# A change to a kernel

A Trainium2 kernel in Tile for eight cores. Each change is traced through the code before it is run; then its result is given, and at the end why.

## The inputs

The reference program's inputs, by name, type and shape, before any split over the cores:

~~~text
x: bfloat16 [4, 384, 64, 64]
L0_conv_ln_w: bfloat16 [384]
L0_conv_ln_b: bfloat16 [384]
L0_conv_in_proj_w: bfloat16 [1536, 384]
L0_conv_conv_w: bfloat16 [768, 1, 4]
L0_conv_conv_b: bfloat16 [768]
L0_conv_x_proj_w: bfloat16 [56, 768]
L0_conv_dt_w: bfloat16 [768, 24]
L0_conv_dt_b: bfloat16 [768]
L0_conv_A_log: bfloat16 [768, 16]
L0_conv_D: bfloat16 [768]
L0_conv_out_proj_w: bfloat16 [384, 768]
L1_conv_w_qkv: bfloat16 [1152, 384]
L1_conv_b_qkv: bfloat16 [1152]
L1_conv_w_proj: bfloat16 [384, 384]
L1_conv_b_proj: bfloat16 [384]
L1_conv_rel_bias: bfloat16 [12, 7, 7]
~~~

## The kernel

This version passes the check below.

~~~python
from concourse import mybir
import concourse.bass as bass
from concourse.masks import make_identity
BF = mybir.dt.bfloat16
F32 = mybir.dt.float32
ALU = mybir.AluOpType
AF = mybir.ActivationFunctionType
AX = mybir.AxisListType
T = 512
NCH = 8
NS = 16
EPS = 1e-5
NEG = -1.0e30
def input_shard_spec():
    return {
        "x": (("core_a", "core_b"), None, None, None),
        "L0_conv_conv_w": ("hbm", None, None),
        "L0_conv_conv_b": ("hbm",),
        "L0_conv_x_proj_w": (None, "hbm"),
        "L0_conv_dt_w": ("hbm", None),
        "L0_conv_dt_b": ("hbm",),
        "L0_conv_A_log": ("hbm", None),
        "L0_conv_D": ("hbm",),
        "L0_conv_out_proj_w": (None, "hbm"),
    }
def kernel(tc, ins, outs):
    nc = tc.nc
    out = outs[0]
    V, S, G, PE = nc.vector, nc.scalar, nc.gpsimd, nc.tensor
    pid = nc.partition_id()
    half = pid % 2
    partner = (pid // 2) * 2 + 1 - pid % 2
    RG = [list(range(8))]
    x = ins["x"]
    nc_allow = nc.allow_low_precision(reason="bf16 operands as in the reference inputs")
    nc_allow.__enter__()
    xd_dram = [nc.dram_tensor(f"xd_dram{k}", [8, 80, T], BF) for k in range(NCH)]
    cc_dram = [nc.dram_tensor(f"cc_dram{k}", [16, T], BF) for k in range(NCH)]
    po_dram = [nc.dram_tensor(f"po_dram{k}", [8, 128, 3, T], BF) for k in range(NCH)]
    bias_dram = nc.dram_tensor("bias_dram", [128, 12 * 14 * 22], BF)
    with tc.sbuf_pool(name="const", bufs=1) as cp, tc.sbuf_pool(name="big", bufs=1) as bigp:
        ident = cp.tile([128, 128], BF, name="ident")
        make_identity(nc, ident[:])
        ones = cp.tile([128, 128], BF, name="ones")
        V.memset(ones[:], 1.0)
        epsb = cp.tile([128, 1], F32, name="epsb")
        V.memset(epsb[:], EPS)
        mhalf = cp.tile([128, 1], F32, name="mhalf")
        V.memset(mhalf[:], -0.5)
        R = bigp.tile([128, 3, 70, 70], BF, name="R")
        for ct in range(3):
            nc.sync.dma_start(
                out=R[:, ct, 3:67, 3:67],
                in_=x[0, ct * 128 : (ct + 1) * 128, :, :],
            )
        Gs = cp.tile([128, 3, 384], F32, name="Gs")
        wqT = cp.tile([128, 3, 1152], BF, name="wqT")
        wpT = cp.tile([128, 3, 384], BF, name="wpT")
        bqkv = cp.tile([128, 9], F32, name="bqkv")
        bproj = cp.tile([128, 3], F32, name="bproj")
        WT = cp.tile([128, 3, 768], BF, name="WT")
        wbias = cp.tile([128, 6], F32, name="wbias")
        cwd = cp.tile([128, 3, 4, 128], BF, name="cwd")
        Dd = cp.tile([128, 3, 128], BF, name="Dd")
        An = cp.tile([128, 3, NS], F32, name="An")
        cb = cp.tile([128, 3], F32, name="cb")
        dtb = cp.tile([128, 3], F32, name="dtb")
        xpT = cp.tile([128, 3, 80], BF, name="xpT")
        dtT = cp.tile([24, 384], BF, name="dtT")
        opT = cp.tile([128, 3, 384], BF, name="opT")
        so1 = cp.tile([128, 3, 2], F32, name="so1")
        so2 = cp.tile([128, 3, 2], F32, name="so2")
        xsum = cp.tile([128, 3, NCH], F32, name="xsum")
        xsq = cp.tile([128, 3, NCH], F32, name="xsq")
        carry = cp.tile([128, NS, 3], F32, name="carry")
        def finish_stats(sp, pp, mean_e2, so):
            for m in range(3):
                ps = pp.tile([128, 512], F32, tag="misc", name="gst")
                for k in range(3):
                    PE.matmul(ps[:, 0:2], lhsT=Gs[:, k, m * 128 : (m + 1) * 128], rhs=mean_e2[:, k, :],
                              start=(k == 0), stop=(k == 2))
                g = sp.tile([128, 2], F32, tag="gstat", name="gstat")
                V.tensor_copy(g[:], ps[:, 0:2])
                v = sp.tile([128, 1], F32, tag="gvar", name="gvar")
                V.tensor_tensor(out=v[:], in0=g[:, 0:1], in1=g[:, 0:1], op=ALU.mult)
                V.tensor_tensor(out=v[:], in0=g[:, 1:2], in1=v[:], op=ALU.subtract)
                V.tensor_scalar(out=v[:], in0=v[:], scalar1=EPS, scalar2=None, op0=ALU.add)
                G.tensor_tensor(out=so[:, m, 0:1], in0=v[:], in1=mhalf[:], op=ALU.pow)
                V.scalar_tensor_tensor(out=so[:, m, 1:2], in0=g[:, 0:1], scalar=-1.0, in1=so[:, m, 0:1],
                                       op0=ALU.mult, op1=ALU.mult)
        with tc.sbuf_pool(name="prep", bufs=1) as wp, tc.psum_pool(name="prepps", bufs=2) as pp:
            M = wp.tile([32, 384], F32, name="M")
            G.memset(M[:], 1.0)
            G.affine_select(out=M[:], in_=M[:], pattern=[[1, 384]], compare_op=ALU.is_ge, fill=0.0, base=0,
                            channel_multiplier=-12)
            G.affine_select(out=M[:], in_=M[:], pattern=[[-1, 384]], compare_op=ALU.is_ge, fill=0.0, base=11,
                            channel_multiplier=12)
            for k in range(3):
                ps = pp.tile([128, 512], F32, tag="misc", name="psG")
                PE.matmul(ps[:, 0:384], lhsT=M[:, k * 128 : (k + 1) * 128], rhs=M[:, :], start=True, stop=True)
                V.tensor_scalar(out=Gs[:, k, :], in0=ps[:, 0:384], scalar1=1.0 / 12.0, scalar2=None, op0=ALU.mult)
            def vec3(name, src, n=3):
                t = wp.tile([128, n], BF, name=name + "_bf")
                nc.scalar.dma_start(out=t[:], in_=src.rearrange("(t p) -> p t", p=128))
                return t
            lnw = vec3("lnw", ins["L0_conv_ln_w"])
            lnb = vec3("lnb", ins["L0_conv_ln_b"])
            t = vec3("cb", ins["L0_conv_conv_b"]); V.tensor_copy(cb[:], t[:])
            t = vec3("dtb", ins["L0_conv_dt_b"]); V.tensor_copy(dtb[:], t[:])
            Dv = vec3("Dv", ins["L0_conv_D"])
            Dvf = wp.tile([128, 3], F32, name="Dvf"); V.tensor_copy(Dvf[:], Dv[:])
            t = vec3("bqkv", ins["L1_conv_b_qkv"], 9); V.tensor_copy(bqkv[:], t[:])
            t = vec3("bproj", ins["L1_conv_b_proj"]); V.tensor_copy(bproj[:], t[:])
            lnwf = wp.tile([128, 3], F32, name="lnwf"); V.tensor_copy(lnwf[:], lnw[:])
            cw = wp.tile([128, 3, 4], BF, name="cw")
            nc.scalar.dma_start(out=cw[:], in_=ins["L0_conv_conv_w"].rearrange("(t p) o k -> p t (o k)", p=128))
            cwf = wp.tile([128, 3, 4], F32, name="cwf"); V.tensor_copy(cwf[:], cw[:])
            al = wp.tile([128, 3, NS], BF, name="al")
            nc.scalar.dma_start(out=al[:], in_=ins["L0_conv_A_log"].rearrange("(t p) n -> p t n", p=128))
            S.activation(out=An[:], in_=al[:], func=AF.Exp)
            V.tensor_scalar(out=An[:], in0=An[:], scalar1=-1.0, scalar2=None, op0=ALU.mult)
            wrow = wp.tile([128, 2, 3, 384], BF, name="wrow")
            wsrc = ins["L0_conv_in_proj_w"].rearrange("(j hh t p) c -> hh p j t c", j=2, hh=2, p=128)
            for j in range(2):
                nc.sync.dma_start(out=wrow[:, j], in_=wsrc[bass.ds(half, 1), :, j].rearrange("o p t c -> (o p) t c"))
            WTr = wp.tile([128, 3, 768], BF, name="WTr")
            for k in range(3):
                ps = pp.tile([128, 768], BF, tag="tr", name="psT")
                for i in range(6):
                    PE.transpose(ps[:, i * 128 : (i + 1) * 128], wrow[:, i // 3, i % 3, k * 128 : (k + 1) * 128], ident[:])
                S.copy(out=WTr[:, k, :], in_=ps[:])
                V.tensor_scalar(out=WT[:, k, :], in0=ps[:], scalar1=lnwf[:, k : k + 1], scalar2=None, op0=ALU.mult)
            psb = pp.tile([128, 512], F32, tag="misc", name="psb")
            for i in range(6):
                for k in range(3):
                    PE.matmul(psb[:, i : i + 1], lhsT=WTr[:, k, i * 128 : (i + 1) * 128], rhs=lnb[:, k : k + 1],
                              start=(k == 0), stop=(k == 2))
            V.tensor_copy(wbias[:], psb[:, 0:6])
            for hf in range(2):
                ps = pp.tile([128, 512], F32, tag="misc", name="pscm")
                for k in range(3):
                    PE.matmul(ps[:, 0:384], lhsT=ones[:], rhs=WT[:, k, hf * 384 : (hf + 1) * 384],
                              start=(k == 0), stop=(k == 2))
                cm = wp.tile([128, 384], F32, tag="cm", name="cm")
                V.tensor_copy(cm[:], ps[:, 0:384])
                for k in range(3):
                    V.scalar_tensor_tensor(out=WT[:, k, hf * 384 : (hf + 1) * 384], in0=cm[:], scalar=-1.0 / 384.0,
                                           in1=WT[:, k, hf * 384 : (hf + 1) * 384], op0=ALU.mult, op1=ALU.add)
            for dt in range(3):
                for k in range(4):
                    V.tensor_scalar(out=cwd[:, dt, k, :], in0=ident[:], scalar1=cwf[:, dt, k : k + 1], scalar2=None,
                                    op0=ALU.mult)
                V.tensor_scalar(out=Dd[:, dt, :], in0=ident[:], scalar1=Dvf[:, dt : dt + 1], scalar2=None, op0=ALU.mult)
            xprow = wp.tile([56, 384], BF, name="xprow")
            nc.scalar.dma_start(out=xprow[:], in_=ins["L0_conv_x_proj_w"][:, :])
            V.memset(xpT[:], 0.0)
            ps = pp.tile([128, 768], BF, tag="tr", name="psT2")
            for dt in range(3):
                PE.transpose(ps[:, dt * 64 : dt * 64 + 56], xprow[:, dt * 128 : (dt + 1) * 128], ident[0:56, 0:56])
            for dt in range(3):
                V.tensor_copy(xpT[:, dt, 0:24], ps[:, dt * 64 : dt * 64 + 24])
                V.tensor_copy(xpT[:, dt, 32:48], ps[:, dt * 64 + 24 : dt * 64 + 40])
                V.tensor_copy(xpT[:, dt, 64:80], ps[:, dt * 64 + 40 : dt * 64 + 56])
            dtrow = wp.tile([128, 3, 24], BF, name="dtrow")
            nc.scalar.dma_start(out=dtrow[:], in_=ins["L0_conv_dt_w"].rearrange("(t p) r -> p t r", p=128))
            ps = pp.tile([128, 768], BF, tag="tr", name="psT3")
            for dt in range(3):
                PE.transpose(ps[0:24, dt * 128 : (dt + 1) * 128], dtrow[:, dt, :], ident[:])
            V.tensor_copy(dtT[:], ps[0:24, 0:384])
            oprow = wp.tile([128, 3, 384], BF, name="oprow")
            nc.scalar.dma_start(out=oprow[:], in_=ins["L0_conv_out_proj_w"].rearrange("(t p) d -> p t d", p=128))
            qrow = wp.tile([128, 9, 384], BF, name="qrow")
            nc.scalar.dma_start(out=qrow[:], in_=ins["L1_conv_w_qkv"].rearrange("(t p) c -> p t c", p=128))
            prow = wp.tile([128, 3, 384], BF, name="prow")
            nc.scalar.dma_start(out=prow[:], in_=ins["L1_conv_w_proj"].rearrange("(t p) c -> p t c", p=128))
            me1 = wp.tile([128, 3, 2], F32, name="me1")
            for ct in range(3):
                st = wp.tile([128, 8, 6], F32, tag="bst", name="bst")
                for q in range(8):
                    xs = wp.tile([128, 512], BF, tag="xs", bufs=3, name="xs")
                    G.tensor_copy(xs[:].rearrange("p (a b) -> p a b", b=64), R[:, ct, 3 + q * 8 : 11 + q * 8, 3:67])
                    V.bn_stats(out=st[:, q, :], in_=xs[:])
                mv = wp.tile([128, 2], F32, tag="mv", name="mv")
                V.bn_aggr(out=mv[:], in_=st[:])
                V.tensor_copy(me1[:, ct, 0:1], mv[:, 0:1])
                V.scalar_tensor_tensor(out=me1[:, ct, 1:2], in0=mv[:, 0:1], scalar=mv[:, 0:1], in1=mv[:, 1:2],
                                       op0=ALU.mult, op1=ALU.add)
            finish_stats(wp, pp, me1, so1)
            for k in range(3):
                ps = pp.tile([128, 768], BF, tag="tr", name="psT4")
                for i in range(3):
                    PE.transpose(ps[:, i * 128 : (i + 1) * 128], oprow[:, i, k * 128 : (k + 1) * 128], ident[:])
                S.copy(out=opT[:, k, :], in_=ps[:, 0:384])
                for hf in range(2):
                    n = 5 if hf == 0 else 4
                    ps = pp.tile([128, 768], BF, tag="tr", name="psT5")
                    for i in range(n):
                        PE.transpose(ps[:, i * 128 : (i + 1) * 128], qrow[:, hf * 5 + i, k * 128 : (k + 1) * 128], ident[:])
                    S.copy(out=wqT[:, k, hf * 640 : hf * 640 + n * 128], in_=ps[:, 0 : n * 128])
                ps = pp.tile([128, 768], BF, tag="tr", name="psT6")
                for i in range(3):
                    PE.transpose(ps[:, i * 128 : (i + 1) * 128], prow[:, i, k * 128 : (k + 1) * 128], ident[:])
                S.copy(out=wpT[:, k, :], in_=ps[:, 0:384])
            negt = wp.tile([128, 12 * 14 * 22], BF, name="negt")
            G.memset(negt[:], NEG)
            nc.scalar.dma_start(out=bias_dram[:, :], in_=negt[:])
            ROW = 12 * 14 * 22
            flat = bias_dram[:, :].flatten()
            rb = ins["L1_conv_rel_bias"]
            for qi in range(8):
                for hd in range(12):
                    off = qi * (16 * ROW + 22) + hd * 308
                    dst = bass.AP(tensor=flat.tensor, offset=flat.offset + off,
                                  ap=[[ROW + 1, 16], [22, 7], [1, 7]])
                    nc.sync.dma_start(out=dst, in_=rb[hd].unsqueeze(0).to_broadcast([16, 7, 7]))
        with (
            tc.sbuf_pool(name="m2", bufs=2) as p2,
            tc.sbuf_pool(name="m3", bufs=3) as p3,
            tc.sbuf_pool(name="m4", bufs=4) as p4,
            tc.psum_pool(name="psy", bufs=1) as psy,
            tc.psum_pool(name="psb", bufs=3) as psbp,
            tc.psum_pool(name="psm", bufs=2) as psm,
        ):
            st = [dict() for _ in range(NCH)]
            def pre1(k):
                d = st[k]
                xr = R[:, :, 3 + 8 * k : 11 + 8 * k, 3:67]
                g = p2.tile([128, 3, T], BF, tag="g", name="g")
                sq = p2.tile([128, 3, T], BF, tag="sq", name="sq")
                for ct in range(3):
                    V.tensor_scalar(out=g[:, ct, :].rearrange("p (a b) -> p a b", b=64), in0=xr[:, ct],
                                    scalar1=so1[:, ct, 0:1], scalar2=so1[:, ct, 1:2], op0=ALU.mult, op1=ALU.add)
                S.activation(out=sq[:], in_=g[:], func=AF.Square)
                ps1 = psm.tile([128, T], F32, tag="m", name="ps1")
                for ct in range(3):
                    PE.matmul(ps1[:], lhsT=ones[:], rhs=g[:, ct, :], start=(ct == 0), stop=(ct == 2))
                m2 = p2.tile([128, T], F32, tag="m2", name="m2")
                S.activation(out=m2[:], in_=ps1[:], func=AF.Square, scale=1.0 / 384.0)
                ps2 = psm.tile([128, T], F32, tag="m", name="ps2")
                for ct in range(3):
                    PE.matmul(ps2[:], lhsT=ones[:], rhs=sq[:, ct, :], start=(ct == 0), stop=(ct == 2))
                var = p2.tile([128, T], F32, tag="var", name="var")
                V.scalar_tensor_tensor(out=var[:], in0=ps2[:], scalar=1.0 / 384.0, in1=m2[:], op0=ALU.mult,
                                       op1=ALU.subtract)
                rstd = p2.tile([128, T], BF, tag="rstd", name="rstd")
                S.activation(out=var[:], in_=var[:], func=AF.Ln, bias=epsb[:])
                S.activation(out=rstd[:], in_=var[:], func=AF.Exp, scale=-0.5)
                V.tensor_tensor(out=g[:], in0=g[:], in1=rstd[:].unsqueeze(1).to_broadcast([128, 3, T]), op=ALU.mult)
                xb = p2.tile([128, 3, T + 3], BF, tag="xb", name="xb")
                d["xb"] = xb
                if k == 0:
                    G.memset(xb[:, :, 0:3], 0.0)
                else:
                    G.tensor_copy(xb[:, :, 0:3], st[k - 1]["xb"][:, :, T : T + 3])
                for i in range(3):
                    ps = psm.tile([128, T], F32, tag="m", name="psx")
                    for ct in range(3):
                        PE.matmul(ps[:], lhsT=WT[:, ct, i * 128 : (i + 1) * 128], rhs=g[:, ct, :], start=(ct == 0),
                                  stop=(ct == 2))
                    S.activation(out=xb[:, i, 3 : T + 3], in_=ps[:], func=AF.Identity, bias=wbias[:, i : i + 1])
                xc = p2.tile([128, 3, T], BF, tag="xc", name="xc")
                d["xc"] = xc
                for i in range(3):
                    ps = psm.tile([128, T], F32, tag="m", name="psc")
                    for kk in range(4):
                        PE.matmul(ps[:], lhsT=cwd[:, i, kk, :], rhs=xb[:, i, kk : kk + T], start=(kk == 0), stop=(kk == 3))
                    S.activation(out=xc[:, i, :], in_=ps[:], func=AF.Silu, bias=cb[:, i : i + 1])
                zs = p2.tile([128, 3, T], BF, tag="zs", name="zs")
                d["zs"] = zs
                for i in range(3):
                    ps = psm.tile([128, T], F32, tag="m", name="psz")
                    for ct in range(3):
                        PE.matmul(ps[:], lhsT=WT[:, ct, 384 + i * 128 : 384 + (i + 1) * 128], rhs=g[:, ct, :],
                                  start=(ct == 0), stop=(ct == 2))
                    S.activation(out=zs[:, i, :], in_=ps[:], func=AF.Silu, bias=wbias[:, 3 + i : 4 + i])
                ps = psm.tile([128, T], F32, tag="m", name="psd")
                for i in range(3):
                    PE.matmul(ps[0:80, :], lhsT=xpT[:, i, :], rhs=xc[:, i, :], start=(i == 0), stop=(i == 2))
                xd = p2.tile([80, T], BF, tag="xd", name="xd")
                d["xd"] = xd
                S.copy(out=xd[:], in_=ps[0:80, :])
                with tc.collective(replica_groups=RG, shared_outs=[xd_dram[k][:, :, :]], sems=1) as c:
                    inc = c.remote_dma_broadcast_einops(xd_dram[k][:, :, :], xd[:], remote_sem=c.sems[0],
                                                        repeat="R p f -> S R p f")
                    c.wait_inc(c.sems[0], inc, acquire=[xd_dram[k][:, :, :]])
            def pre2(k):
                d = st[k]
                xdp = p2.tile([80, T], BF, tag="xdp", name="xdp")
                nc.sync.dma_start(out=xdp[:], in_=xd_dram[k][bass.ds(partner, 1)].rearrange("o p f -> (o p) f"))
                xs = p2.tile([80, T], BF, tag="xs", name="xs")
                V.tensor_tensor(out=xs[:], in0=d["xd"][:], in1=xdp[:], op=ALU.add)
                nc.sync.dma_start(out=cc_dram[k][:, :], in_=xs[64:80, :])
                Cb = p2.tile([128, NS, T], BF, tag="Cb", name="Cb")
                d["Cb"] = Cb
                nc.sync.dma_start(out=Cb[:], in_=cc_dram[k][:, :].unsqueeze(0).to_broadcast([128, NS, T]))
                dtt = p2.tile([128, 3, T], BF, tag="dt", name="dtt")
                d["dt"] = dtt
                for i in range(3):
                    ps = psm.tile([128, T], F32, tag="m", name="psdt")
                    PE.matmul(ps[:], lhsT=dtT[:, i * 128 : (i + 1) * 128], rhs=xs[0:24, :], start=True, stop=True)
                    S.activation(out=dtt[:, i, :], in_=ps[:], func=AF.Softplus, bias=dtb[:, i : i + 1])
                psB = psm.tile([128, 4, NS], BF, tag="m", name="psB")
                for b in range(4):
                    PE.transpose(psB[:, b, :], xs[32:48, b * 128 : (b + 1) * 128], ident[32:48, 32:48])
                BT = p2.tile([128, 4, NS], F32, tag="BT", name="BT")
                d["BT"] = BT
                V.tensor_copy(BT[:], psB[:])
                u = p2.tile([128, 3, T], BF, tag="u", name="u")
                V.tensor_tensor(out=u[:], in0=dtt[:], in1=d["xc"][:], op=ALU.mult)
                uT = p2.tile([128, 4, 384], BF, tag="uT", name="uT")
                d["uT"] = uT
                for b in range(4):
                    ps = psm.tile([128, 384], BF, tag="m", name="psu")
                    for i in range(3):
                        PE.transpose(ps[:, i * 128 : (i + 1) * 128], u[:, i, b * 128 : (b + 1) * 128], ident[:])
                    S.copy(out=uT[:, b, :], in_=ps[:])
            def diag(k, n):
                d = st[k]
                dg = p4.tile([128, 4, 128], BF, tag="dg", bufs=6, name="dg")
                if n % 4 == 3:
                    for b in range(4):
                        S.mul(out=dg[:, b, :], in_=ident[:], mul=d["BT"][:, b, n : n + 1])
                else:
                    G.affine_select(out=dg[:], in_=d["BT"][:, :, n : n + 1].to_broadcast([128, 4, 128]),
                                    pattern=[[0, 4], [-1, 128]], compare_op=ALU.is_equal, fill=0.0, base=0,
                                    channel_multiplier=1)
                return dg
            def scan(k, hooks):
                d = st[k]
                y = [psy.tile([128, T], F32, tag=f"y{i}", name=f"y{i}") for i in range(3)]
                for i in range(3):
                    PE.matmul(y[i][:], lhsT=Dd[:, i, :], rhs=d["xc"][:, i, :], start=True, stop=False)
                for n in range(NS):
                    dg = diag(k, n)
                    h = p3.tile([128, 3, T], BF, tag="h", name="h")
                    for i in range(3):
                        dA = p4.tile([128, T], BF, tag="dA", bufs=6, name="dA")
                        S.activation(out=dA[:], in_=d["dt"][:, i, :], func=AF.Exp, scale=An[:, i, n : n + 1])
                        b_ps = psbp.tile([128, T], F32, tag="b", name="b_ps")
                        for b in range(4):
                            PE.matmul(b_ps[:, b * 128 : (b + 1) * 128], lhsT=d["uT"][:, b, i * 128 : (i + 1) * 128],
                                      rhs=dg[:, b, :], start=True, stop=True)
                        V.tensor_tensor_scan(out=h[:, i, :], data0=dA[:], data1=b_ps[:],
                                             initial=0.0 if k == 0 else carry[:, n, i : i + 1], op0=ALU.mult, op1=ALU.add)
                    hC = p3.tile([128, 3, T], BF, tag="hC", name="hC")
                    G.tensor_tensor(out=hC[:], in0=h[:], in1=d["Cb"][:, n, :].unsqueeze(1).to_broadcast([128, 3, T]),
                                    op=ALU.mult)
                    if k < NCH - 1:
                        G.tensor_copy(carry[:, n, :], h[:, :, T - 1])
                    for i in range(3):
                        PE.matmul(y[i][:], lhsT=ident[:], rhs=hC[:, i, :], start=False, stop=(n == NS - 1))
                    if n in hooks:
                        hooks[n]()
                yz = p2.tile([128, 3, T], BF, tag="yz", name="yz")
                d["yz"] = yz
                for i in range(3):
                    V.tensor_tensor(out=yz[:, i, :], in0=y[i][:], in1=d["zs"][:, i, :], op=ALU.mult)
            def post1(k):
                d = st[k]
                own = p2.tile([128, 3, T], BF, tag="own", name="own")
                d["own"] = own
                for c in range(3):
                    ps = psm.tile([128, T], F32, tag="m", name="pso")
                    for i in range(3):
                        PE.matmul(ps[:], lhsT=opT[:, i, c * 128 : (c + 1) * 128], rhs=d["yz"][:, i, :], start=(i == 0),
                                  stop=(i == 2))
                    S.copy(out=own[:, c, :], in_=ps[:])
                with tc.collective(replica_groups=RG, shared_outs=[po_dram[k][:, :, :, :]], sems=1) as c:
                    inc = c.remote_dma_broadcast_einops(po_dram[k][:, :, :, :], own[:], remote_sem=c.sems[0],
                                                        repeat="R p t f -> S R p t f")
                    c.wait_inc(c.sems[0], inc, acquire=[po_dram[k][:, :, :, :]])
            def post2(k):
                d = st[k]
                pt = p2.tile([128, 3, T], BF, tag="pt", name="pt")
                nc.sync.dma_start(out=pt[:], in_=po_dram[k][bass.ds(partner, 1)].rearrange("o p t f -> (o p) t f"))
                for c in range(3):
                    xr = R[:, c, 3 + 8 * k : 11 + 8 * k, 3:67]
                    ps = psm.tile([128, T], F32, tag="m", name="psr")
                    PE.matmul(ps[:], lhsT=ident[:], rhs=d["own"][:, c, :], start=True, stop=False)
                    PE.matmul(ps[:], lhsT=ident[:], rhs=xr, start=False, stop=False)
                    PE.matmul(ps[:], lhsT=ident[:], rhs=pt[:, c, :], start=False, stop=True)
                    S.activation(out=xr, in_=ps[:].rearrange("p (a b) -> p a b", b=64), func=AF.Identity,
                                 accum_out=xsum[:, c, k : k + 1])
                    jk = p2.tile([128, T], BF, tag="jk", name="jk")
                    S.activation(out=jk[:], in_=ps[:], func=AF.Square, accum_out=xsq[:, c, k : k + 1])
                rows = R[:, :, 3 + 8 * k : 11 + 8 * k, :]
                for c in range(3):
                    G.tensor_copy(rows[:, c, :, 0:3], rows[:, c, :, 3:4].to_broadcast([128, 8, 3]))
                    G.tensor_copy(rows[:, c, :, 67:70], rows[:, c, :, 66:67].to_broadcast([128, 8, 3]))
            pre1(0)
            pre2(0)
            for k in range(NCH):
                hooks = {}
                if k > 0:
                    hooks[1] = lambda k=k: post1(k - 1)
                    hooks[10] = lambda k=k: post2(k - 1)
                if k + 1 < NCH:
                    hooks[3] = lambda k=k: pre1(k + 1)
                    hooks[8] = lambda k=k: pre2(k + 1)
                scan(k, hooks)
            post1(NCH - 1)
            post2(NCH - 1)
        with (
            tc.sbuf_pool(name="a1", bufs=1) as a1,
            tc.sbuf_pool(name="a2", bufs=2) as a2,
            tc.sbuf_pool(name="a3", bufs=3) as a3,
            tc.psum_pool(name="pS", bufs=3) as pS,
            tc.psum_pool(name="pT", bufs=2) as pT,
            tc.psum_pool(name="pO", bufs=1) as pO,
            tc.psum_pool(name="pM", bufs=2) as pM,
        ):
            bm = a1.tile([128, 12, 308], BF, name="bm")
            nc.sync.dma_start(out=bm[:], in_=bias_dram[:, :].rearrange("p (h k) -> p h k", h=12))
            for c in range(3):
                G.tensor_copy(R[:, c, 0:3, :], R[:, c, 3:4, :].to_broadcast([128, 3, 70]))
                G.tensor_copy(R[:, c, 67:70, :], R[:, c, 66:67, :].to_broadcast([128, 3, 70]))
            me2 = a1.tile([128, 3, 2], F32, name="me2")
            V.tensor_reduce(out=me2[:, :, 0], in_=xsum[:], axis=AX.X, op=ALU.add)
            V.tensor_reduce(out=me2[:, :, 1], in_=xsq[:], axis=AX.X, op=ALU.add)
            V.tensor_scalar(out=me2[:], in0=me2[:], scalar1=1.0 / 4096.0, scalar2=None, op0=ALU.mult)
            finish_stats(a1, _Tagged(pM, "m"), me2, so2)
            xp = a1.tile([128, 3, 38, 70], BF, name="xp")
            for c in range(3):
                V.tensor_copy(xp[:, c], R[:, c, bass.ds(half * 32, 38), :])
            wqs = a1.tile([128, 3, 1152], BF, name="wqs")
            for k in range(3):
                V.tensor_scalar(out=wqs[:, k, :], in0=wqT[:, k, :], scalar1=so2[:, k, 0:1], scalar2=None, op0=ALU.mult)
            o2b = a1.tile([128, 3], BF, name="o2b")
            V.tensor_copy(o2b[:], so2[:, :, 1])
            psq = pM.tile([128, 512], F32, tag="m", name="psq")
            for i in range(9):
                for k in range(3):
                    PE.matmul(psq[:, i : i + 1], lhsT=wqT[:, k, i * 128 : (i + 1) * 128], rhs=o2b[:, k : k + 1],
                              start=(k == 0), stop=(k == 2))
            bq = a1.tile([128, 9], F32, name="bq")
            V.tensor_tensor(out=bq[:], in0=psq[:, 0:9], in1=bqkv[:], op=ALU.add)
            SC = 32.0 ** -0.5
            V.tensor_scalar(out=bq[:, 0:3], in0=bq[:, 0:3], scalar1=SC, scalar2=None, op0=ALU.mult)
            bvb = a1.tile([128, 3], BF, name="bvb")
            V.tensor_copy(bvb[:], bq[:, 6:9])
            psp = pM.tile([128, 512], F32, tag="m", name="psp")
            for i in range(3):
                for k in range(3):
                    PE.matmul(psp[:, i : i + 1], lhsT=wpT[:, k, i * 128 : (i + 1) * 128], rhs=bvb[:, k : k + 1],
                              start=(k == 0), stop=(k == 2))
            bp = a1.tile([128, 3], F32, name="bp")
            V.tensor_tensor(out=bp[:], in0=psp[:, 0:3], in1=bproj[:], op=ALU.add)
            Q = a1.tile([128, 3, 4, 4, 128], BF, name="Q")
            K = a1.tile([128, 3, 38, 70], BF, name="K")
            Sn = []
            for i in range(4):
                t = a1.tile([128, 309], F32, name=f"Sn{i}")
                V.memset(t[:, 308:309], -NEG)
                Sn.append(t)
            def qk_rows(i, q0, nq, k0, nk):
                if nq:
                    ps = pM.tile([128, 512], F32, tag="m", name="psQ")
                    for k in range(3):
                        PE.matmul(ps[:, 0 : nq * 64], lhsT=wqs[:, k, i * 128 : (i + 1) * 128],
                                  rhs=xp[:, k, 3 + q0 : 3 + q0 + nq, 3:67], start=(k == 0), stop=(k == 2))
                    S.activation(out=Q[:, i, q0 // 8].rearrange("p c (a b) -> p a c b", b=16),
                                 in_=ps[:, 0 : nq * 64].rearrange("p (a c b) -> p a c b", c=4, b=16),
                                 func=AF.Identity, scale=SC, bias=bq[:, i : i + 1])
                ps = pM.tile([128, 512], F32, tag="m", name="psK")
                for k in range(3):
                    PE.matmul(ps[:, 0 : nk * 70], lhsT=wqs[:, k, 384 + i * 128 : 384 + (i + 1) * 128],
                              rhs=xp[:, k, k0 : k0 + nk, :], start=(k == 0), stop=(k == 2))
                S.activation(out=K[:, i, k0 : k0 + nk, :], in_=ps[:, 0 : nk * 70].rearrange("p (a b) -> p a b", b=70),
                             func=AF.Identity, bias=bq[:, 3 + i : 4 + i])
            cnt = 0
            for br in range(4):
                krows = [(0, 7), (7, 7)] if br == 0 else [(14 + (br - 1) * 8, 4), (18 + (br - 1) * 8, 4)]
                for i in range(3):
                    qk_rows(i, br * 8, 8, *krows[0])
                    qk_rows(i, 0, 0, *krows[1])
                OT = a2.tile([128, 3, 8, 64], BF, tag="OT", name="OT")
                for cbk in range(4):
                    xw = a2.tile([128, 3, 309], BF, tag="xw", name="xw")
                    G.memset(xw[:, :, 308:309], 0.0)
                    G.tensor_copy(xw[:, :, 0:308].rearrange("p c (a b) -> p c a b", b=22),
                                  xp[:, :, br * 8 : br * 8 + 14, cbk * 16 : cbk * 16 + 22])
                    Vt = a2.tile([128, 3, 384], BF, tag="Vt", name="Vt")
                    for j in range(3):
                        ps = pM.tile([128, 512], F32, tag="m", name="psV")
                        for k in range(3):
                            PE.matmul(ps[0:103, 0:384], lhsT=xw[:, k, j * 103 : (j + 1) * 103], rhs=wqs[:, k, 768:1152],
                                      start=(k == 0), stop=(k == 2))
                        S.copy(out=Vt[0:103, j, :], in_=ps[0:103, 0:384])
                    nm = a2.tile([128, 12], F32, tag="nm", name="nm")
                    rs = a2.tile([128, 12], F32, tag="rs", name="rs")
                    O = pO.tile([128, 384], F32, tag="O", name="O")
                    for hd in range(12):
                        ot, pb = hd // 4, 32 * (hd % 4)
                        ps = pS.tile([128, 512], F32, tag="S", name="psS")
                        PE.matmul(ps[:, 0:308], lhsT=Q[pb : pb + 32, ot, br, cbk, :],
                                  rhs=K[pb : pb + 32, ot, br * 8 : br * 8 + 14, cbk * 16 : cbk * 16 + 22], start=True,
                                  stop=True)
                        sn = Sn[cnt % 4]
                        cnt += 1
                        V.tensor_tensor_reduce(out=sn[:, 0:308], in0=ps[:, 0:308], in1=bm[:, hd, :], scale=-1.0,
                                               scalar=3.0e38, op0=ALU.add, op1=ALU.min, accum_out=nm[:, hd : hd + 1])
                        P = a3.tile([128, 309], BF, tag="P", name="P")
                        S.activation(out=P[:], in_=sn[:], func=AF.Exp, scale=-1.0, bias=nm[:, hd : hd + 1],
                                     accum_out=rs[:, hd : hd + 1])
                        pt_ps = pT.tile([128, 3, 128], BF, tag="pt", name="pt_ps")
                        for j in range(3):
                            PE.transpose(pt_ps[0:103, j, :], P[:, j * 103 : (j + 1) * 103], ident[:])
                        PTt = a3.tile([128, 3, 128], BF, tag="PT", name="PTt")
                        if hd % 2 == 0:
                            V.tensor_copy(PTt[0:103], pt_ps[0:103])
                        else:
                            S.copy(out=PTt[0:103], in_=pt_ps[0:103])
                        for j in range(3):
                            PE.matmul(O[:, hd * 32 : hd * 32 + 32], lhsT=PTt[0:103, j, :],
                                      rhs=Vt[0:103, j, hd * 32 : hd * 32 + 32], start=(j == 0), stop=(j == 2))
                    ri = a2.tile([128, 12], F32, tag="ri", name="ri")
                    V.reciprocal(ri[:], rs[:])
                    On = a2.tile([128, 384], BF, tag="On", name="On")
                    V.tensor_tensor(out=On[:].rearrange("p (h c) -> p h c", c=32),
                                    in0=O[:].rearrange("p (h c) -> p h c", c=32),
                                    in1=ri[:].unsqueeze(2).to_broadcast([128, 12, 32]), op=ALU.mult)
                    po_ps = pM.tile([128, 3, 128], BF, tag="m", name="po_ps")
                    for k in range(3):
                        PE.transpose(po_ps[:, k, :], On[:, k * 128 : (k + 1) * 128], ident[:])
                    for k in range(3):
                        V.tensor_copy(OT[:, k, :, cbk * 16 : (cbk + 1) * 16],
                                      po_ps[:, k, :].rearrange("p (a b) -> p a b", b=16))
                fin = a2.tile([128, 3, 512], BF, tag="fin", name="fin")
                for c in range(3):
                    ps = pM.tile([128, 512], F32, tag="m", name="psF")
                    for k in range(3):
                        PE.matmul(ps[:], lhsT=wpT[:, k, c * 128 : (c + 1) * 128], rhs=OT[:, k].rearrange("p a b -> p (a b)"),
                                  start=(k == 0), stop=False)
                    PE.matmul(ps[:], lhsT=ident[:], rhs=xp[:, c, 3 + br * 8 : 11 + br * 8, 3:67], start=False, stop=True)
                    S.activation(out=fin[:, c, :], in_=ps[:], func=AF.Identity, bias=bp[:, c : c + 1])
                ev = a2.tile([128, 8, 3, 512], BF, tag="ev", name="ev")
                with tc.collective(replica_groups=RG, shared_outs=[ev[:]], sems=1) as c:
                    inc = c.remote_dma_broadcast_einops(ev[:], fin[:], remote_sem=c.sems[0], repeat="R p t f -> S p R t f")
                    c.wait_inc(c.sems[0], inc, acquire=[ev[:]])
                for r in range(8):
                    r0 = (r % 2) * 32 + br * 8
                    nc.sync.dma_start(
                        out=out[r // 2, :, r0 : r0 + 8, :].rearrange("(t p) a b -> p t (a b)", p=128),
                        in_=ev[:, r],
                    )
class _Tagged:
    def __init__(self, pool, tag):
        self.pool, self.tag = pool, tag
    def tile(self, shape, dtype, tag=None, name=None):
        return self.pool.tile(shape, dtype, tag=self.tag, name=name)
~~~

## The check

Each version is built for the chip and then run in the instruction-level simulator with its race detector on. The run must end, and the outputs must be finite and agree with the reference within bounds. A version can fail by a data race, a semaphore race, a deadlock, NaN or inf, wrong values, a read of memory that it has not written, or a refusal by the build. The simulator fills memory that was never written with NaN and refuses most reads of bytes that still belong to an earlier tile. Tile gives a tile its slot at its first write; tiles of one tag take their slots in the order in which the code first writes them, while other ready work may be reordered; a deadlock over slots is found when the kernel is built.

## Change 1, to the kernel above

~~~diff
--- before.py
+++ after.py
@@ -37,7 +37,8 @@
     xd_dram = [nc.dram_tensor(f"xd_dram{k}", [8, 80, T], BF) for k in range(NCH)]
     cc_dram = [nc.dram_tensor(f"cc_dram{k}", [16, T], BF) for k in range(NCH)]
     po_dram = [nc.dram_tensor(f"po_dram{k}", [8, 128, 3, T], BF) for k in range(NCH)]
-    bias_dram = nc.dram_tensor("bias_dram", [128, 12 * 14 * 22], BF)
+    bias_dram = nc.dram_tensor("bias_dram", [64, 12 * 14 * 14], BF)
+    v_dram = nc.dram_tensor("v_dram", [2660, 12 * 33], BF)
     with tc.sbuf_pool(name="const", bufs=1) as cp, tc.sbuf_pool(name="big", bufs=1) as bigp:
         ident = cp.tile([128, 128], BF, name="ident")
         make_identity(nc, ident[:])
@@ -201,18 +202,18 @@
                 for i in range(3):
                     PE.transpose(ps[:, i * 128 : (i + 1) * 128], prow[:, i, k * 128 : (k + 1) * 128], ident[:])
                 S.copy(out=wpT[:, k, :], in_=ps[:, 0:384])
-            negt = wp.tile([128, 12 * 14 * 22], BF, name="negt")
+            negt = wp.tile([64, 12 * 14 * 14], BF, name="negt")
             G.memset(negt[:], NEG)
             nc.scalar.dma_start(out=bias_dram[:, :], in_=negt[:])
-            ROW = 12 * 14 * 22
+            ROW = 12 * 14 * 14
             flat = bias_dram[:, :].flatten()
             rb = ins["L1_conv_rel_bias"]
             for qi in range(8):
                 for hd in range(12):
-                    off = qi * (16 * ROW + 22) + hd * 308
+                    off = qi * (8 * ROW + 14) + hd * 196
                     dst = bass.AP(tensor=flat.tensor, offset=flat.offset + off,
-                                  ap=[[ROW + 1, 16], [22, 7], [1, 7]])
-                    nc.sync.dma_start(out=dst, in_=rb[hd].unsqueeze(0).to_broadcast([16, 7, 7]))
+                                  ap=[[ROW + 1, 8], [14, 7], [1, 7]])
+                    nc.sync.dma_start(out=dst, in_=rb[hd].unsqueeze(0).to_broadcast([8, 7, 7]))
         with (
             tc.sbuf_pool(name="m2", bufs=2) as p2,
             tc.sbuf_pool(name="m3", bufs=3) as p3,
@@ -409,8 +410,9 @@
             tc.psum_pool(name="pO", bufs=1) as pO,
             tc.psum_pool(name="pM", bufs=2) as pM,
         ):
-            bm = a1.tile([128, 12, 308], BF, name="bm")
-            nc.sync.dma_start(out=bm[:], in_=bias_dram[:, :].rearrange("p (h k) -> p h k", h=12))
+            bm = a1.tile([128, 12, 196], BF, name="bm")
+            for hf in range(2):
+                nc.sync.dma_start(out=bm[64 * hf : 64 * hf + 64], in_=bias_dram[:, :].rearrange("p (h k) -> p h k", h=12))
             for c in range(3):
                 G.tensor_copy(R[:, c, 0:3, :], R[:, c, 3:4, :].to_broadcast([128, 3, 70]))
                 G.tensor_copy(R[:, c, 67:70, :], R[:, c, 66:67, :].to_broadcast([128, 3, 70]))
@@ -445,86 +447,137 @@
                               start=(k == 0), stop=(k == 2))
             bp = a1.tile([128, 3], F32, name="bp")
             V.tensor_tensor(out=bp[:], in0=psp[:, 0:3], in1=bproj[:], op=ALU.add)
-            Q = a1.tile([128, 3, 4, 4, 128], BF, name="Q")
+            Q = a1.tile([128, 3, 4, 4, 2, 64], BF, name="Q")
             K = a1.tile([128, 3, 38, 70], BF, name="K")
-            Sn = []
-            for i in range(4):
-                t = a1.tile([128, 309], F32, name=f"Sn{i}")
-                V.memset(t[:, 308:309], -NEG)
-                Sn.append(t)
-            def qk_rows(i, q0, nq, k0, nk):
-                if nq:
-                    ps = pM.tile([128, 512], F32, tag="m", name="psQ")
-                    for k in range(3):
-                        PE.matmul(ps[:, 0 : nq * 64], lhsT=wqs[:, k, i * 128 : (i + 1) * 128],
-                                  rhs=xp[:, k, 3 + q0 : 3 + q0 + nq, 3:67], start=(k == 0), stop=(k == 2))
-                    S.activation(out=Q[:, i, q0 // 8].rearrange("p c (a b) -> p a c b", b=16),
-                                 in_=ps[:, 0 : nq * 64].rearrange("p (a c b) -> p a c b", c=4, b=16),
-                                 func=AF.Identity, scale=SC, bias=bq[:, i : i + 1])
+            VE = 12 * 33
+            vts = []
+            for i in range(3):
+                t = a1.tile([128, 12, 33], BF, name=f"vt{i}")
+                G.memset(t[:, :, 32:33], 1.0)
+                vts.append(t)
+            xpf = xp[:].rearrange("p c a b -> p c (a b)")
+            def v_rows(i):
+                m = min(128, 2660 - i * 128)
+                ps = pM.tile([128, 512], F32, tag="m", name="psV")
+                for k in range(3):
+                    PE.matmul(ps[0:m, 0:384], lhsT=xpf[:, k, i * 128 : i * 128 + m], rhs=wqs[:, k, 768:1152],
+                              start=(k == 0), stop=(k == 2))
+                t = vts[i % 3]
+                S.copy(out=t[0:m, :, 0:32], in_=ps[0:m, 0:384].rearrange("p (h c) -> p h c", c=32))
+                nc.sync.dma_start(out=v_dram[i * 128 : i * 128 + m, :], in_=t[0:m].rearrange("p h c -> p (h c)"))
+            def q_rows(i, q0):
+                ps = pM.tile([128, 512], F32, tag="m", name="psQ")
+                for k in range(3):
+                    PE.matmul(ps[:], lhsT=wqs[:, k, i * 128 : (i + 1) * 128],
+                              rhs=xp[:, k, 3 + q0 : 11 + q0, 3:67], start=(k == 0), stop=(k == 2))
+                for ab in range(2):
+                    o = Q[:, i, q0 // 8, :, ab, :].rearrange("p c (a b) -> p a c b", b=8)
+                    V.tensor_scalar(out=o, in0=ps[:].rearrange("p (a c s b) -> p a c s b", c=4, s=2, b=8)[:, :, :, ab, :],
+                                    scalar1=SC, scalar2=bq[:, i : i + 1], op0=ALU.mult, op1=ALU.add)
+            def k_rows(i, k0, nk):
                 ps = pM.tile([128, 512], F32, tag="m", name="psK")
                 for k in range(3):
                     PE.matmul(ps[:, 0 : nk * 70], lhsT=wqs[:, k, 384 + i * 128 : 384 + (i + 1) * 128],
                               rhs=xp[:, k, k0 : k0 + nk, :], start=(k == 0), stop=(k == 2))
                 S.activation(out=K[:, i, k0 : k0 + nk, :], in_=ps[:, 0 : nk * 70].rearrange("p (a b) -> p a b", b=70),
                              func=AF.Identity, bias=bq[:, 3 + i : 4 + i])
-            cnt = 0
-            for br in range(4):
-                krows = [(0, 7), (7, 7)] if br == 0 else [(14 + (br - 1) * 8, 4), (18 + (br - 1) * 8, 4)]
-                for i in range(3):
-                    qk_rows(i, br * 8, 8, *krows[0])
-                    qk_rows(i, 0, 0, *krows[1])
-                OT = a2.tile([128, 3, 8, 64], BF, tag="OT", name="OT")
-                for cbk in range(4):
-                    xw = a2.tile([128, 3, 309], BF, tag="xw", name="xw")
-                    G.memset(xw[:, :, 308:309], 0.0)
-                    G.tensor_copy(xw[:, :, 0:308].rearrange("p c (a b) -> p c a b", b=22),
-                                  xp[:, :, br * 8 : br * 8 + 14, cbk * 16 : cbk * 16 + 22])
-                    Vt = a2.tile([128, 3, 384], BF, tag="Vt", name="Vt")
-                    for j in range(3):
-                        ps = pM.tile([128, 512], F32, tag="m", name="psV")
-                        for k in range(3):
-                            PE.matmul(ps[0:103, 0:384], lhsT=xw[:, k, j * 103 : (j + 1) * 103], rhs=wqs[:, k, 768:1152],
-                                      start=(k == 0), stop=(k == 2))
-                        S.copy(out=Vt[0:103, j, :], in_=ps[0:103, 0:384])
-                    nm = a2.tile([128, 12], F32, tag="nm", name="nm")
-                    rs = a2.tile([128, 12], F32, tag="rs", name="rs")
-                    O = pO.tile([128, 384], F32, tag="O", name="O")
-                    for hd in range(12):
-                        ot, pb = hd // 4, 32 * (hd % 4)
-                        ps = pS.tile([128, 512], F32, tag="S", name="psS")
-                        PE.matmul(ps[:, 0:308], lhsT=Q[pb : pb + 32, ot, br, cbk, :],
-                                  rhs=K[pb : pb + 32, ot, br * 8 : br * 8 + 14, cbk * 16 : cbk * 16 + 22], start=True,
-                                  stop=True)
-                        sn = Sn[cnt % 4]
-                        cnt += 1
-                        V.tensor_tensor_reduce(out=sn[:, 0:308], in0=ps[:, 0:308], in1=bm[:, hd, :], scale=-1.0,
+            tiles = [(br, cbk) for br in range(4) for cbk in range(4)]
+            NG = 3
+            groups = [(ti, g) for ti in range(16) for g in range(NG)]
+            ctx = {}
+            vflat = v_dram[:, :].flatten()
+            def tile_begin(ti):
+                br, cbk = tiles[ti]
+                if cbk == 0:
+                    rows = {0: (0, 14), 1: (14, 8), 2: (22, 8), 3: (30, 8)}[br]
+                    v0 = 0 if br == 0 else (rows[0] * 70 + 127) // 128
+                    v1 = ((rows[0] + rows[1]) * 70 + 127) // 128
+                    for i in range(v0, v1):
+                        v_rows(i)
+                    for i in range(3):
+                        q_rows(i, br * 8)
+                        if br == 0:
+                            k_rows(i, 0, 7)
+                            k_rows(i, 7, 7)
+                        else:
+                            k_rows(i, rows[0], 4)
+                            k_rows(i, rows[0] + 4, 4)
+                    ctx["OT", br] = a2.tile([128, 3, 8, 64], BF, tag="OT", name="OT")
+                Vw = a2.tile([128, 2, 2, 12, 33], BF, tag="Vw", name="Vw")
+                for ab in range(2):
+                    for j in range(2):
+                        off = ((br * 8 + 7 * j) * 70 + cbk * 16 + 8 * ab) * VE
+                        src = bass.AP(tensor=vflat.tensor, offset=vflat.offset + off,
+                                      ap=[[70 * VE, 7], [VE, 14], [1, VE]])
+                        nc.sync.dma_start(out=Vw[0:98, ab, j].rearrange("p h c -> p (h c)"), in_=src)
+                ctx["Vw", ti] = Vw
+                ctx["nm", ti] = a2.tile([128, 12], F32, tag="nm", name="nm")
+            def stage_a(ti, g):
+                br, cbk = tiles[ti]
+                nm = ctx["nm", ti]
+                P = a3.tile([128, 4, 196], BF, tag="P", name="P")
+                ctx["P", ti, g] = P
+                sn = a3.tile([128, 4, 196], F32, tag="sn", name="sn")
+                for hp in range(2):
+                    ps = pS.tile([128, 2, 196], F32, tag="S", name="psS")
+                    for h2 in range(2):
+                        pb = 32 * (hp * 2 + h2)
+                        for ab in range(2):
+                            PE.matmul(ps[64 * ab : 64 * ab + 64, h2, :], lhsT=Q[pb : pb + 32, g, br, cbk, ab, :],
+                                      rhs=K[pb : pb + 32, g, br * 8 : br * 8 + 14, cbk * 16 + 8 * ab : cbk * 16 + 8 * ab + 14],
+                                      start=True, stop=True)
+                    for h2 in range(2):
+                        hh = hp * 2 + h2
+                        hd = g * 4 + hh
+                        V.tensor_tensor_reduce(out=sn[:, hh, :], in0=ps[:, h2, :], in1=bm[:, hd, :], scale=-1.0,
                                                scalar=3.0e38, op0=ALU.add, op1=ALU.min, accum_out=nm[:, hd : hd + 1])
-                        P = a3.tile([128, 309], BF, tag="P", name="P")
-                        S.activation(out=P[:], in_=sn[:], func=AF.Exp, scale=-1.0, bias=nm[:, hd : hd + 1],
-                                     accum_out=rs[:, hd : hd + 1])
-                        pt_ps = pT.tile([128, 3, 128], BF, tag="pt", name="pt_ps")
-                        for j in range(3):
-                            PE.transpose(pt_ps[0:103, j, :], P[:, j * 103 : (j + 1) * 103], ident[:])
-                        PTt = a3.tile([128, 3, 128], BF, tag="PT", name="PTt")
-                        if hd % 2 == 0:
-                            V.tensor_copy(PTt[0:103], pt_ps[0:103])
-                        else:
-                            S.copy(out=PTt[0:103], in_=pt_ps[0:103])
-                        for j in range(3):
-                            PE.matmul(O[:, hd * 32 : hd * 32 + 32], lhsT=PTt[0:103, j, :],
-                                      rhs=Vt[0:103, j, hd * 32 : hd * 32 + 32], start=(j == 0), stop=(j == 2))
-                    ri = a2.tile([128, 12], F32, tag="ri", name="ri")
-                    V.reciprocal(ri[:], rs[:])
-                    On = a2.tile([128, 384], BF, tag="On", name="On")
-                    V.tensor_tensor(out=On[:].rearrange("p (h c) -> p h c", c=32),
-                                    in0=O[:].rearrange("p (h c) -> p h c", c=32),
-                                    in1=ri[:].unsqueeze(2).to_broadcast([128, 12, 32]), op=ALU.mult)
-                    po_ps = pM.tile([128, 3, 128], BF, tag="m", name="po_ps")
-                    for k in range(3):
-                        PE.transpose(po_ps[:, k, :], On[:, k * 128 : (k + 1) * 128], ident[:])
-                    for k in range(3):
-                        V.tensor_copy(OT[:, k, :, cbk * 16 : (cbk + 1) * 16],
-                                      po_ps[:, k, :].rearrange("p (a b) -> p a b", b=16))
+                        S.activation(out=P[:, hh, :], in_=sn[:, hh, :], func=AF.Exp, scale=-1.0, bias=nm[:, hd : hd + 1])
+            def stage_b(ti, g):
+                P = ctx.pop(("P", ti, g))
+                pt_ps = pT.tile([128, 4, 2, 128], BF, tag="pt", name="pt_ps")
+                for hh in range(4):
+                    for j in range(2):
+                        PE.transpose(pt_ps[0:98, hh, j, :], P[:, hh, j * 98 : (j + 1) * 98], ident[:])
+                PTt = a3.tile([128, 4, 2, 128], BF, tag="PT", name="PTt")
+                ctx["PT", ti, g] = PTt
+                if g == 1:
+                    S.copy(out=PTt[0:98], in_=pt_ps[0:98])
+                else:
+                    V.tensor_copy(PTt[0:98], pt_ps[0:98])
+            def stage_c(ti, g):
+                br, cbk = tiles[ti]
+                PTt = ctx.pop(("PT", ti, g))
+                Vw = ctx["Vw", ti]
+                if g == 0:
+                    ctx["O", ti] = pO.tile([128, 12, 33], F32, tag="O", name="O")
+                O = ctx["O", ti]
+                for hh in range(4):
+                    hd = g * 4 + hh
+                    for ab in range(2):
+                        for j in range(2):
+                            PE.matmul(O[64 * ab : 64 * ab + 64, hd, :], lhsT=PTt[0:98, hh, j, 64 * ab : 64 * ab + 64],
+                                      rhs=Vw[0:98, ab, j, hd, :], start=(j == 0), stop=(j == 1))
+                if g == NG - 1:
+                    tile_end(ti)
+            def tile_end(ti):
+                br, cbk = tiles[ti]
+                O = ctx.pop(("O", ti))
+                ri = a2.tile([128, 12], F32, tag="ri", name="ri")
+                V.reciprocal(ri[:], O[:, :, 32])
+                On = a2.tile([128, 384], BF, tag="On", name="On")
+                V.tensor_tensor(out=On[:].rearrange("p (h c) -> p h c", c=32), in0=O[:, :, 0:32],
+                                in1=ri[:].unsqueeze(2).to_broadcast([128, 12, 32]), op=ALU.mult)
+                po_ps = pM.tile([128, 3, 2, 8, 8], BF, tag="m", name="po_ps")
+                for k in range(3):
+                    PE.transpose(po_ps[:, k].rearrange("p s a b -> p (s a b)"), On[:, k * 128 : (k + 1) * 128], ident[:])
+                OT = ctx["OT", br]
+                for k in range(3):
+                    S.copy(out=OT[:, k, :, cbk * 16 : (cbk + 1) * 16].rearrange("p a (s b) -> p s a b", s=2),
+                           in_=po_ps[:, k])
+                if cbk == 3:
+                    band_end(br)
+            def band_end(br):
+                OT = ctx.pop(("OT", br))
                 fin = a2.tile([128, 3, 512], BF, tag="fin", name="fin")
                 for c in range(3):
                     ps = pM.tile([128, 512], F32, tag="m", name="psF")
@@ -543,6 +596,20 @@
                         out=out[r // 2, :, r0 : r0 + 8, :].rearrange("(t p) a b -> p t (a b)", p=128),
                         in_=ev[:, r],
                     )
+            n = len(groups)
+            for i in range(n + 3):
+                if i < n:
+                    ti, g = groups[i]
+                    if g == 0:
+                        if ti == 0:
+                            tile_begin(0)
+                        if ti + 1 < 16:
+                            tile_begin(ti + 1)
+                    stage_a(*groups[i])
+                if 0 <= i - 1 < n:
+                    stage_b(*groups[i - 1])
+                if 0 <= i - 2 < n:
+                    stage_c(*groups[i - 2])
 class _Tagged:
     def __init__(self, pool, tag):
         self.pool, self.tag = pool, tag
~~~

### Trace

1. The diff, hunk by hunk.
   - `bias_dram` shrinks to [64, 2352], and `v_dram` [2660, 396] is new.
   - `negt`, `ROW` and the bias destination pattern move to an 8x8 query block with a 14x14 key block.
   - `bm` becomes [128, 12, 196], loaded by two DMAs.
   - `Q` gains an `ab` axis. The `Sn` tiles go, and `vt0..vt2` with a column of ones appear.
   - `v_rows`, `q_rows` and `k_rows` use PSUM tag "m" (2 slots).
   - `Vw` has 2 slots and is filled from `v_dram`.
   - `stage_a` puts two heads into one PSUM tile of tag "S". `stage_b` uses tag "pt". `stage_c` uses tag "O" with a 33rd column for the row sum.
   - `tile_end` and `band_end` finish, and a three-stage loop over 48 groups drives it all.

2. Bias indices. The offset is `qi * (8 * ROW + 14) + hd * 196` plus qj*(ROW+1) plus a*14+b. The row is qi*8+qj and the key is (qi+a, qj+b). The last element is at row 63, 11*196 + 13*14 + 13 = 2351, inside 2352. Both halves of `bm` are filled (0:64 and 64:128), matching partition 64*ab + query.

3. V row coverage. Band 0 gives tiles 0..7 (rows to 1023, needs 980). Band 1 gives 8..12 (to 1663, needs 1540). Band 2 gives 13..16 (to 2175, needs 2100). Band 3 gives 17..20, the last with m = 2660-2560 = 100. Reads peak at row 31+6 = 37 and column 48+8+13 = 69, index 2659. Nothing is skipped or out of bounds.

4. Are the ones written before the store of `t[0:m]`? `G.memset(t[:, :, 32:33], 1.0)` covers all partitions, and `S.copy(out=t[0:m, :, 0:32]` covers the rest. Reuse at i+3 is an ordinary tracked write after a DMA read. The DRAM order from `v_dram` write to `Vw` read is of the kind used for `bias_dram`, whose hand-built pattern is also written and later read.

5. The `Vw` load pairs `Vw[0:98, ab, j]`, viewed as [98, 396], with a source pattern [7, 14, 396]. Element counts agree (38808) and the order is right: partition 14*a+b. May a builder refuse unequal dimension lists? The Trainium skill's rule for the DMA engine count compares the slowest dimension of each pattern, which allows them to differ. The builder's own test is not printed, so this stays a modest risk.

6. Slots of `Vw`. At i=3, `tile_begin(2)` asks for the slot of `Vw(0)`, last read in `stage_c(0,2)` at i=4. That stage needs P, PT and `O(0)`, none of which depends on `Vw(2)`, so other ready work proceeds and the load follows. At i=9, `tile_begin(4)` puts psV, psQ and psK of tag "m" ahead of `po_ps(2)` (i=10). Even if `v_rows(8)` had to follow the `Vw(3)` read, that read waits on `stage_c(1,2)` at i=7, which needs `O(1)` and hence `tile_end(0)`, whose "m" tile is earlier. No cycle closes. At the end, i=49 runs `stage_c(15,2)`.

7. Spaces. PSUM: S 3, pt 2, O 1, m 2, total 8 banks; sizes are 1568, 2048, 1584 and at most 2048 bytes. SBUF in the attention phase: const 27064, R 29400, a1 58296, a2 69504, a3 20256, total 204520 bytes. Against about 208 KiB that leaves about 8,300 bytes before small padding.

8. Arithmetic. In `q_rows`, `(a c s b)` indexed by `ab` gives a, c, b, matching `o`; SC and the pre-scaled `bq` repeat the old scale and bias. P columns j*98 are key rows 7j..7j+6, the same as `Vw`. Column 32 of O is the sum of P. `po_ps` columns are (s a b) and go to column cbk*16+8s+b. Values agree with the old mathematics.

9. Accumulation in O. `start=(j == 0)` clears the bank's bits over 64 partitions, but each j pair closes before the next pair begins. K is 98, so every matmul spans all row groups; only column tiles differ.

10. Scores. `ps = pS.tile([128, 2, 196], F32` is one bank. First trip, hp=0: h2=0 has pb=0, contraction partitions 0:32, writing partitions 0:64 and 64:128 at columns 0:196. Then h2=1 has pb=32, contraction partitions 32:64, writing the same partitions at columns 196:392. Is anything ordering the row tile at 0 against the row tile at 32? Both are TensorE instructions with no consumer between them; the first `V.tensor_tensor_reduce` comes after all four matmuls. No wait results, only queue order.

11. Does queue order suffice? The Trainium skill's PSUM page says different row tiles may not access one bank at the same time, that software must synchronise them, and that two such writes into one bank and quadrant were measured to raise PSUM_COLLISION at four or more fp32 columns, even though matmuls complete in order. Here the writes are 196 columns wide, and disjoint columns do not help since the conflict is by bank and quadrant.

12. Did the old code have this? There each head had its own `psS` tile, so consecutive row tiles met different banks, and reuse of a bank waited on the VectorE read. The merge of two heads removes that separation. Middle trip, hp=1: pb=64 and pb=96 share the next bank. The last trip (15, 2) repeats it, 96 pairs in all.

13. Other operands. K=32, M=64 at partitions 64*ab keeps starts at legal multiples of 32. `PE.transpose` into bf16 [98, 128] runs is contiguous. `tensor_scalar` from PSUM to bf16 SBUF with one immediate and one [128,1] scalar is ordinary.

14. Weighing. Indexing, coverage, slots, space and values hold. The `Vw` load's unequal shapes could be refused at build, but no printed line says so. The one break with a stated rule is two row tiles writing one bank with nothing between them, in the first group and every later one. The expected failure is a PSUM bank conflict. The doubt is whether the simulator's detector models row-tile concurrency or accepts TensorE queue order.

Verdict before the run: it fails with a data race (chance of passing: 42 in 100).

### Result

The version failed with a data race.

~~~text
concourse.bass_interp.WorkerRaceCondition: Worker process crashed during simulation: 1 (exit code 1), 2 (exit code 1), 3 (exit code 1), 4 (exit code 1), 5 (exit code 1), 6 (exit code 1), 7 (exit code 1), 8 (exit code 1)
Worker 1 raised bass_rust.PsumBankConflict: PSUM bank conflict (core 0): PE WRITE(psS_6691) and the earlier PE WRITE(psS_6691) both use PSUM bank 0, partitions 0-31, and nothing orders them: the earlier instruction is PE instruction #5463 and engine PE is only synchronized with PE instructions through #5449. PSUM collision: two Tensor Engine matmuls from different row tiles (stationary operands at SBUF partitions 0 and 32, tiling mode 32x64) write the same PSUM bank quadrant (partitions 0-63 and 0-63) without ordering. The PE array runs different row tiles of one tiling mode concurrently; on t [cut]
Prior Instruction I-6692 :  PE Matmult out=[dt.float32@psS_6691_set:[[392, 64], [1, 196]]] in=[dt.bfloat16@K_6573_set:[[7980, 32], [70, 14], [1, 14]], dt.bfloat16@Q_6572_set:[[6144, 32], [1, 64]]] start_tensor_calc=True stop_tensor_calc=True tile_size=(32, 64) tile_position=(0, 0) ldweights=False  layer=timed_kernel
Current Instruction I-6694 :  PE Matmult out=[dt.float32@psS_6691_set+196:[[392, 64], [1, 196]]] in=[dt.bfloat16@K_6573_set+255360:[[7980, 32], [70, 14], [1, 14]], dt.bfloat16@Q_6572_set+196608:[[6144, 32], [1, 64]]] start_tensor_calc=True stop_tensor_calc=True tile_size=(32, 64) tile_position=(32, 0) ldweights=False  layer=timed_kernel
Prior Instruction Traceback:
File "kernel.py", line 608, in kernel
stage_a(*groups[i])
File "kernel.py", line 526, in stage_a
PE.matmul(ps[64 * ab : 64 * ab + 64, h2, :], lhsT=Q[pb : pb + 32, g, br, cbk, ab, :],
~~~

## Trying a fix

Steps 10 and 11 found it: instructions I-6692 and I-6694 are the h2=0 and h2=1 writes, row tiles 0 and 32, both in `psS_6691`, bank 0, with PE ordered only through #5449 against #5463. Each head needs its own PSUM tile.

~~~diff
--- before.py
+++ after.py
@@ -520,9 +520,9 @@
                 sn = a3.tile([128, 4, 196], F32, tag="sn", name="sn")
                 for hp in range(2):
-                    ps = pS.tile([128, 2, 196], F32, tag="S", name="psS")
+                    pss = [pS.tile([128, 196], F32, tag="S", name="psS") for _ in range(2)]
                     for h2 in range(2):
                         pb = 32 * (hp * 2 + h2)
                         for ab in range(2):
-                            PE.matmul(ps[64 * ab : 64 * ab + 64, h2, :], lhsT=Q[pb : pb + 32, g, br, cbk, ab, :],
+                            PE.matmul(pss[h2][64 * ab : 64 * ab + 64, :], lhsT=Q[pb : pb + 32, g, br, cbk, ab, :],
                                       rhs=K[pb : pb + 32, g, br * 8 : br * 8 + 14, cbk * 16 + 8 * ab : cbk * 16 + 8 * ab + 14],
                                       start=True, stop=True)
@@ -530,5 +530,5 @@
                         hh = hp * 2 + h2
                         hd = g * 4 + hh
-                        V.tensor_tensor_reduce(out=sn[:, hh, :], in0=ps[:, h2, :], in1=bm[:, hd, :], scale=-1.0,
+                        V.tensor_tensor_reduce(out=sn[:, hh, :], in0=pss[h2][:], in1=bm[:, hd, :], scale=-1.0,
                                                scalar=3.0e38, op0=ALU.add, op1=ALU.min, accum_out=nm[:, hd : hd + 1])
                         S.activation(out=P[:, hh, :], in_=sn[:, hh, :], func=AF.Exp, scale=-1.0, bias=nm[:, hd : hd + 1])
~~~

Two live tiles have different banks, and tag S reuses one of its 3 slots only after the VectorE read of its earlier head, which orders the row tiles. The pair needs two slots, so PSUM stays at 8 banks. Within a head only the column tile changes. The build already got past slots and the `Vw` load; wrong values or a `v_dram` race could still be hidden behind the first fault. Chance of passing: 86 in 100.

The patched version passed the check.

The run confirms that one PSUM tile per head closes the bank conflict and that no wrong values or `v_dram` race lay behind it; the patched version was not run on a chip. The patch cures the fault. It gives up the two-head tile, so the fourth head of a group waits for the read of the first. The three edits work only as one. The printed code shows no other place to mend.

## Why change 1 failed

The deciding rule is in the message and in the Trainium skill's "PSUM — Partial Sum Buffer": different row tiles may not access one bank at the same time, disjoint columns included, and software must order them. Before the change one `psS` per head kept them apart, and a bank came back only after its VectorE read.

A chip would be harmed: that page measured error 1004 at four or more fp32 columns.

The trace in hindsight. The forecast was right. Steps 10 to 12 decided it, and the pair in step 10 is the one the message prints. Recounted, these hold: V index 2659, 38808 elements per `Vw` load, 20256 bytes of a3, 96 shared tiles. The result settles step 14's doubt over whether the detector models row-tile concurrency, and step 5's guess about the builder: the unequal `Vw` patterns were built. The patched version keeps them and passes. The trace named no second fault, and none appeared.

To carry over. When a change packs small-contraction matmuls into one PSUM tile, list the stationary operands' start partitions: different row tiles of one tiling mode writing the same bank and quadrant need a wait or an explicit drain between them or separate PSUM tiles, since TensorE queue order does not keep them apart.
